# A change to a kernel

A Trainium2 kernel in raw Bass. Each change is traced through the code before it is run; then its result is given, and at the end why.

## The inputs

The reference program's inputs, by name, type and shape:

~~~text
x: float32 [128, 512]
src: int32 [2176]
dst: int32 [2176]
L0_gnn_W: float32 [8, 512, 64]
L0_gnn_a: float32 [8, 128, 1]
L0_ffn_r_w1: float32 [512, 128]
L0_ffn_r_b1: float32 [128]
L0_ffn_r_w2: float32 [128, 3]
L0_ffn_r_b2: float32 [3]
L0_ffn_wq0: float32 [512, 512]
L0_ffn_wk0: float32 [512, 512]
L0_ffn_wv0: float32 [512, 512]
L0_ffn_wo0: float32 [512, 512]
L0_ffn_wq1: float32 [512, 512]
L0_ffn_wk1: float32 [512, 256]
L0_ffn_wv1: float32 [512, 256]
L0_ffn_wo1: float32 [512, 512]
L0_ffn_wq2: float32 [512, 512]
L0_ffn_wk2: float32 [512, 64]
L0_ffn_wv2: float32 [512, 64]
L0_ffn_wo2: float32 [512, 512]
L1_gnn_norm1_g: float32 [512]
L1_gnn_norm1_b: float32 [512]
L1_gnn_norm2_g: float32 [512]
L1_gnn_norm2_b: float32 [512]
L1_gnn_W_conv: float32 [512, 512]
L1_gnn_b_conv: float32 [512]
L1_gnn_Wq: float32 [512, 512]
L1_gnn_Wk: float32 [512, 512]
L1_gnn_Wv: float32 [512, 512]
L1_gnn_Wo: float32 [512, 512]
L1_gnn_proj: float32 [256, 64]
L1_ffn_w_q: float32 [512, 512]
L1_ffn_keys: float32 [8, 256, 2, 32]
L1_ffn_weight_down_embed: float32 [2048, 512]
L1_ffn_weight_up_embed: float32 [2048, 512]
L2_gnn_virt_h: float32 [1, 512]
L2_gnn_virt_edge_index: int32 [2, 1]
L2_gnn_Wq: float32 [512, 512]
L2_gnn_Wk: float32 [512, 512]
L2_gnn_Wv: float32 [512, 512]
L2_gnn_bn_gamma: float32 [512]
L2_gnn_bn_beta: float32 [512]
L2_ffn_gate_Wk: float32 [512, 512]
L2_ffn_gate_bk: float32 [512]
L2_ffn_expert_queries: float32 [8, 512]
L2_ffn_Wqkv: float32 [8, 1536, 512]
L2_ffn_bqkv: float32 [8, 1536]
L2_ffn_Wo: float32 [8, 512, 512]
L2_ffn_bo: float32 [8, 512]
L2_ffn_g1: float32 [8, 512]
L2_ffn_be1: float32 [8, 512]
L2_ffn_W1: float32 [8, 64, 512]
L2_ffn_bf1: float32 [8, 64]
L2_ffn_W2: float32 [8, 512, 64]
L2_ffn_bf2: float32 [8, 512]
L2_ffn_g2: float32 [8, 512]
L2_ffn_be2: float32 [8, 512]
L3_gnn_W1: float32 [512, 512]
L3_gnn_b1: float32 [512]
L3_gnn_W2: float32 [512, 512]
L3_gnn_b2: float32 [512]
L3_gnn_W3: float32 [512, 512]
L3_gnn_b3: float32 [512]
L3_ffn_router_w: float32 [512, 8]
L3_ffn_router_b: float32 [8]
L3_ffn_Wi: float32 [8, 512, 2048]
L3_ffn_Wh: float32 [8, 512, 2048]
L3_ffn_b: float32 [8, 2048]
L3_ffn_Wo: float32 [8, 512, 512]
L3_ffn_bo: float32 [8, 512]
~~~

## The kernel

This version passes the check below. Parts that the changes do not touch are left out, as marked.

~~~python
from contextlib import ExitStack
import concourse.bass as bass
from concourse import mybir
F32 = mybir.dt.float32
BF16 = mybir.dt.bfloat16
I32 = mybir.dt.int32
U32 = mybir.dt.uint32
ALU = mybir.AluOpType
ACT = mybir.ActivationFunctionType
AX = mybir.AxisListType
P = 128
D = 512
CH = D // P
H = 8
DH = D // H
# ... lines 16 to 21 stand in the diff
KV_BANKS = (0, 1, 2, 6)
KEYS = 256
TOPK = 16
PICKS = TOPK * TOPK
SEARCH_STEPS = 6
PICK_STEPS = 5
PICK_LAG = 2
E = 8
F2 = 64
# ... lines 31 to 37 stand in the diff
    "conv": ("conv_h_projected", 1), "perf_wo": ("perf_o_projected", 2),
# ... lines 39 to 45 stand in the diff
STEPS = {
    "gat_tensor_steps": [("gat_ht_projected", 2), ("gat_s_projected", 1), ("edges_counted", 1), ("gat_scored", 2),
                         ("gat_h_projected", 1), ("gat_prob_transposed", 2), ("gat_attended", 1)],
    "gat_vector_steps": [("one_hot_ready", 2), ("gat_lr_ready", 3), ("counts_ready", 1), ("gat_max_ready", 2),
# ... lines 50 to 54 left out
    "route_vector_steps": [("route_rows_ready", 1), ("route_mean_ready", 1), ("route_hidden_ready", 1), ("route_logits_ready", 1),
                           ("route_selected", 1), ("gcn_deg_ready", 1), ("adjacency_ready", 2), ("mean_sd_ready", 1),
                           ("gcn_sd_ready", 1)],
# ... lines 58 to 103 left out
LAST = len(L2_STEPS) - 1
# ... lines 105 to 111 left out
L2_LANDED = {(kind, p): 16 * sum(used == slot for _, _, used in L2_LOADS[:n + 1])
             for n, (kind, p, slot) in enumerate(L2_LOADS)}
# ... lines 114 to 123 left out
def build(nc, A, out):
    ctx = ExitStack()
    signals = {}
    def sig(name):
        name = STEP_BASE.get(name, (name, 0))[0]
        if name not in signals:
            signals[name] = ctx.enter_context(nc.semaphore(name))
        return signals[name]
    def at(name, value):
        return sig(name), STEP_BASE.get(name, (name, 0))[1] + value
    with ctx:
        def sb(name, shape, dt=F32):
            return ctx.enter_context(nc.sbuf_tensor(name, shape, dt))
        ps = ctx.enter_context(nc.psum_tensor("ps", [P, 8, 512], F32))
# ... lines 138 to 141 left out
        erows = sb("erows", [P, 2, 5, D])
        r_w1 = erows[:, 1, 0, :].rearrange("p (c n) -> p c n", c=CH)
        r_w2 = sb("r_w2", [P, 3])
# ... lines 145 to 151 stand in the diff
        bf1 = sb("bf1", [2 * F2, E])
# ... lines 153 to 159 stand in the diff
        lstm_hb = sb("lstm_hb", [P, E * 16])
        lstm_bo = sb("lstm_bo", [E, D])
        ident = sb("ident", [P, P])
# ... lines 163 to 165 left out
        ones = sb("ones", [P, P])
# ... lines 167 to 173 left out
        gat_cap = sb("gat_cap", [P, P])
        mean_sd = sb("mean_sd", [P, P])
        gcn_sd = sb("gcn_sd", [P, P])
# ... lines 177 to 183 left out
        y_t = sb("y_t", [P, CH, P])
        z_t = sb("z_t", [P, CH, P])
# ... lines 186 to 191 left out
        ctxv = sb("ctxv", [P, D])
# ... lines 193 to 200 left out
        ln_st = sb("ln_st", [P, 9])
        half_st = sb("half_st", [P, 15])
        part_st = sb("part_st", [P, 27])
        ln_mv = sb("ln_mv", [P, 2])
        ln_rstd = sb("ln_rstd", [P, 1])
# ... lines 206 to 211 left out
        nmax_s = sb("nmax_s", [P, H])
        rsum = sb("rsum", [P, H])
        rinv = sb("rinv", [P, H])
# ... lines 215 to 220 stand in the diff
        r_top = sb("r_top", [1, 8])
        selected = sb("selected", [1, 8], U32)
        small = sb("small", [P, 32])
# ... lines 224 to 252 left out
        for n, name in enumerate(DENSE):
            so_far[n % SLOTS] += 32 if name == "peer_tables" else 16
            landed[name] = so_far[n % SLOTS]
        def slot(name):
            return dense[:, DENSE.index(name) % SLOTS, :]
# ... lines 258 to 261 left out
        def perf_block(w, a):
            r = slice(DH * a, DH * a + DH)
# ... lines 264 to 267 left out
        hd = ctxv[:, :].rearrange("p (g a d) -> p g a d", g=4, a=2)
# ... lines 269 to 309 left out
        def _(sp):
            def load_dense(name):
                n = DENSE.index(name)
                if n >= SLOTS:
                    done, value = DENSE_USED[DENSE[n - SLOTS]]
                    sp.wait_ge(*at(done, value))
                s = sig(f"dense_landed{n % SLOTS}")
                if name == "peer_tables":
                    sp.dma_start(peer_down, A["peer_down"][:, :, 0:PICKS]).then_inc(s, 16)
                    sp.dma_start(peer_up, A["peer_up"][0:PICKS, :].rearrange("(c p) n -> p c n", p=P)).then_inc(s, 16)
                elif name == "l0_W":
                    sp.dma_start(slot(name)[:, 0:CH * D // 2], A[name][:, 0:CH * D // 2]) \
                        .then_inc(sig("gat_w_first_landed"), 16)
                    sp.dma_start(slot(name)[:, CH * D // 2:], A[name][:, CH * D // 2:]).then_inc(s, 16)
                else:
                    sp.dma_start(slot(name), A[name].rearrange("p c n -> p (c n)")).then_inc(s, 16)
            def load_l2(kind, p, e):
                slot = L2_SLOT[kind, p]
                sp.dma_start(l3_rows(slot), A[f"l2_w{kind}"][e]).then_inc(sig(f"weights_landed{slot}"), 16)
            def load_l2_small(e, u):
                sp.dma_start(ew1[:, u], A["l2_w1"][e]).then_inc(sig(f"l2_small_landed{u}"), 16)
                sp.dma_start(ew2[:, u], A["l2_w2"][e]).then_inc(sig(f"l2_small_landed{u}"), 16)
            def load_l2_rows(e, u):
                sp.dma_start(erows[:, u], A["l2_rows"][e].rearrange("(a r) n -> a r n", a=1)
                             .broadcast_to([P, 5, D])).then_inc(sig(f"l2_rows_landed{u}"), 16)
            def load_pair_small(experts):
                for a, e in enumerate(experts):
                    sp.dma_start(ew1[:, a], A["l2_w1"][e]).then_inc(sig("l2_small_landed0"), 16)
                    sp.dma_start(ew2_pair[token_half[a], :], A["l2_w2"][e][0:F2]).then_inc(sig("l2_small_landed0"), 16)
            def load_pair_rows(experts):
                for a, e in enumerate(experts):
                    r = token_half[a]
                    sp.dma_start(erows[:, a, BV, :], A["l2_rows"][e][BV:BV + 1].broadcast_to([P, D])) \
                        .then_inc(sig("l2_rows_landed0"), 16)
                    sp.dma_start(erows[r, 0, 1:5, :], A["l2_rows"][e][1:5].rearrange("(a r) n -> a r n", a=1)
                                 .broadcast_to([DH, 4, D])).then_inc(sig("l2_rows_landed0"), 16)
                    sp.dma_start(bf2_rows[r, :], A["l2_w2"][e][F2:F2 + 1].broadcast_to([DH, D])) \
                        .then_inc(sig("l2_rows_landed0"), 16)
            def load_lstm(e, j, slot):
                sp.dma_start(l3_rows(slot), A["l3_w"][e][j]).then_inc(sig(f"weights_landed{slot}"), 16)
            sp.dma_start(x[:], A["x"]).then_inc(sig("x_landed"), 16)
            load_dense("l0_W")
            sp.dma_start(attn_a, A["gat_a"]).then_inc(sig("gat_a_landed"), 16)
            for n in range(3):
                sp.dma_start(gqa_wq_all[:, n, :], A["gqa_wq"][n]).then_inc(sig("gqa_wq_landed"), 16)
            for tile, name in ((r_w1[:], "r_w1"), (r_w2[:], "r_w2"), (r_b1[:], "r_b1")):
                sp.dma_start(tile, A[name]).then_inc(sig("router_landed"), 16)
            sp.dma_start(r_b2[:], A["r_b2"]).then_inc(sig("router_landed"), 16)
            for n in range(3):
                sp.dma_start(gqa_wk_all[:, n, :], A["gqa_wk"][n]).then_inc(sig("gqa_wk_landed"), 16)
            for name in DENSE[1:SLOTS]:
                load_dense(name)
            sp.dma_start(cols[:], A["cols"]).then_inc(sig("params_landed"), 16)
            sp.dma_start(proj_t[0:DH], A["proj_t"]).then_inc(sig("params_landed"), 16)
            sp.dma_start(proj_t[DH:P], A["proj_t"]).then_inc(sig("params_landed"), 16)
# ... lines 365 to 367 left out
            for tile, name in ((gqa_wv, "wv"), (gqa_wo, "wo")):
                sp.dma_start(tile.rearrange("p c n -> p (c n)"), A[f"gqa_{name}"][variant]) \
                    .then_inc(sig(f"gqa_{name}_landed"), 16)
            for tile, name in ((keys_t[:], "keys_t"), (bqk[:], "bqk"), (bf1[:], "bf1"), (eq_t[:], "eq_t"),
# ... lines 372 to 378 stand in the diff
            sp.wait_ge(*at("residual_summed", 2))
            for kind in "qkvo":
                load_l2(kind, 0, 0)
# ... lines 382 to 463 left out
            load_l2_small(e7, 1)
            sp.wait_ge(*at("l2_o_projected", 12))
            load_lstm(0, 2, 2)
# ... lines 467 to 473 stand in the diff
                return sp.value_load(order[0:1, r:r + 1], min_val=0, max_val=E - 1)
            r1 = expert_of_rank(LSTM_RANKS[1][0])
            load_lstm(r1, 0, 4)
# ... lines 477 to 515 left out
            load_lstm(r2, 0, 2)
            sp.wait_ge(*at("l3_gates_projected", 11))
            load_lstm(r2, 1, 4)
            sp.wait_ge(*at("l3_gates_projected", 12))
# ... lines 520 to 526 stand in the diff
            sp.wait_ge(*at("out_written", 16))
        @block.gpsimd
        def _(pool):
            pool.memset(ident[:], 0.0).then_inc(sig("pool_cleared"), 1)
            pool.memset(gat_r[:], 0.0).then_inc(sig("pool_cleared"), 1)
            pool.memset(minus_half[:], -0.5).then_inc(sig("const_ready"), 1)
            pool.memset(ones[:], 1.0).then_inc(sig("const_ready"), 1)
            pool.iota(iota_i[:], pattern=[[1, P]], base=0, channel_multiplier=0).then_inc(sig("iota_ready"), 1)
            pool.wait_ge(*at("pool_cleared", 2))
            pool.affine_select(out=ident[:], in_=ident[:], compare_op=ALU.not_equal, fill=1.0, base=0,
                               pattern=[[-1, P]], channel_multiplier=1).then_inc(sig("const_ready"), 1)
            pool.wait_ge(*at("const_ready", 3))
            for p0 in (0, 32):
                if p0:
                    pool.wait_ge(*at("gat_r_ready", 1))
                pool.affine_select(out=gat_r[p0:p0 + H], in_=gat_r[p0:p0 + H], compare_op=ALU.not_equal,
# ... lines 543 to 545 left out
            def layer_norm_rstd(k):
                pool.wait_ge(*at("ln_var_ready", k + 1))
                pool.tensor_tensor(ln_rstd[:], ln_mv[:, 1:2], minus_half[:, 0:1], ALU.pow).then_inc(sig("ln_rstd_ready"), 1)
# ... lines 549 to 561 left out
            def head_sums(h):
# ... lines 563 to 565 left out
                pool.tensor_tensor(peer_all[:, h % 4, :].rearrange("p (i j) -> p i j", i=TOPK),
                                   topv[:, h % 4, :].unsqueeze(2).broadcast_to([P, TOPK, TOPK]),
                                   topif[:, h % 4, :].unsqueeze(1).broadcast_to([P, TOPK, TOPK]), ALU.add) \
                    .then_inc(sig("peer_sum_ready"), 1)
            def diagonal(k):
# ... lines 571 to 573 left out
                pool.tensor_scalar(x1_t[:, 0, :], ident[:], pickinv[:, 2 * k:2 * k + 1], None, ALU.mult) \
# ... lines 575 to 586 left out
            pool.affine_select(out=upper, in_=ones[:], compare_op=ALU.is_gt, fill=0.0, base=0,
# ... lines 588 to 597 left out
            def inner_norms(t, first):
                pool.wait_ge(*at("l2_var_ready", t * 2 + first))
                pool.tensor_tensor(ln_rstd[:], ln_mv[:, 1:2], minus_half[:, 0:1], ALU.pow).then_inc(sig("l2_rstd_ready"), 1)
            pool.wait_ge(*at("y_ready", 12))
# ... lines 602 to 621 left out
            pool.wait_ge(*at("x_updated", 6))
# ... lines 623 to 625 left out
        @block.scalar
        def _(act):
            for tile, name in ((src_i[:], "src"), (dst_i[:], "dst")):
                act.dma_start(tile, A[name]).then_inc(sig("edges_landed"), 16)
# ... lines 630 to 636 stand in the diff
            def exps(scores_max, done, n, scale, halves=range(2)):
                for a in halves:
                    act.wait_ge(*at(scores_max, n * 2 + (a + 1)))
                    for g in range(4):
                        s = 4 * a + g
                        last = nc.scalar.activation(prob[:, s, :], ps[:, 3 + a, g * P:(g + 1) * P], ACT.Exp,
                                                    bias=nmax_s[:, s:s + 1], scale=scale, accum_out=rsum[:, s:s + 1])
                    last.then_inc(sig(done), 1)
            layer_norm_t(0)
            for half in range(2):
                act.wait_ge(*at("gat_ht_projected", half + 1))
                nc.scalar.copy(qk_t[:, 2 * half:2 * half + 2, :].rearrange("p c n -> p (c n)"), ps[:, half, 0:2 * P]) \
                    .then_inc(sig("gat_ht_ready"), 1)
            for h in range(H):
                if h % 4 == 0:
                    act.wait_ge(*at("gat_max_ready", h // 4 + 1))
                nc.scalar.activation(prob[:, h, :], prob[:, h, :], ACT.Exp, bias=nmax[:, h:h + 1],
                                     accum_out=rsum[:, h:h + 1]).then_inc(sig("gat_prob_ready"), 1)
            act.wait_ge(*at("gat_prob_transposed", 2))
            nc.scalar.copy(prob_t[:, 4:8, :].rearrange("p h n -> p (h n)"), bank(6)).then_inc(sig("gat_prob_t_ready1"), 1)
            act.wait_ge(*at("gat_out_ready", 1))
            nc.scalar.activation(t1[:], ctxv[:], ACT.Exp, bias=small[:, 0:1], accum_out=small[:, 1:2]) \
                .then_inc(sig("gat_exp_ready"), 1)
            layer_norm_t(1)
            act.wait_ge(*at("route_logits_ready", 1))
            nc.scalar.activation(r_p[0:1, 0:3], r_p[0:1, 0:3], ACT.Exp, bias=small[0:1, 0:1], accum_out=small[0:1, 1:2]) \
# ... lines 663 to 666 left out
            for m in range(CH):
                nc.scalar.copy(gqa_wk[:, m].rearrange("p c n -> p (c n)"),
# ... lines 669 to 671 left out
            nc.scalar.copy(qk_t[:, 0:CH, :].rearrange("p c n -> p (c n)"), bank(0)).then_inc(sig("gqa_q_ready"), 1)
            exps("gqa_max_ready", "gqa_exps_ready", 0, DH ** -0.5)
            act.wait_ge(*at("gqa_prob_transposed", 2))
            nc.scalar.copy(prob_t[:, 4:8, :].rearrange("p h n -> p (h n)"), bank(7)).then_inc(sig("gqa_prob_t_ready1"), 1)
            act.wait_ge(*at("gqa_attended", 1))
            nc.scalar.copy(ctx_t[:].rearrange("p c n -> p (c n)"), bank(4)).then_inc(sig("gqa_ctx_t_ready"), 1)
            layer_norm_t(2)
            act.wait_ge(*at("perf_qk_projected", 1))
            nc.scalar.mul(ctxv[:], bank(0), DH ** -0.25).then_inc(sig("perf_qk_ready"), 1)
            act.wait_ge(*at("perf_blocks_cleared", 1))
            act.wait_ge(*at("perf_qk_transposed", 1))
            for w in (1, 0):
                nc.scalar.copy(*perf_block(w, 0)).then_inc(sig("perf_t_ready_act"), 1)
            act.wait_ge(*at("perf_v_projected", 1))
            act.wait_ge(*at("v_cleared", 1))
            for a in range(2):
                r = slice(DH * a, DH * a + DH)
                last = nc.scalar.copy(pair_v[r, :, a, 0:DH],
# ... lines 690 to 699 left out
            nc.scalar.copy(ctxv[:], bank(3)).then_inc(sig("conv_h_ready"), 1)
            act.wait_ge(*at("perf_kv_done", 1))
            for k in (1, 3):
                nc.scalar.copy(kv_sb[:, k, :], ps[:, KV_BANKS[k], 0:4 * (DH + 1)]).then_inc(sig("perf_kv_ready_act"), 1)
            act.wait_ge(*at("perf_q_transposed", 1))
            nc.scalar.copy(prob_t[:, 4:8, :].rearrange("p h n -> p (h n)"), bank(5)).then_inc(sig("perf_q_t_ready1"), 1)
            act.wait_ge(*at("conv_mixed", 1))
            for c in range(CH):
                last = nc.scalar.activation(ctx_t[:, c, :], ps[:, 3, c * P:(c + 1) * P], ACT.Relu,
                                            bias=cols[:, BCONV, c:c + 1])
            last.then_inc(sig("conv_t_ready"), 1)
            act.wait_ge(*at("perf_ctx_transposed", 1))
            ctx_half(nc.scalar.copy, 1).then_inc(sig("perf_ctx_t_ready1"), 1)
# ... lines 713 to 721 left out
            def diagonal(k):
# ... lines 723 to 725 left out
                nc.scalar.mul(x1_t[:, 1, :], ident[:], pickinv[:, 2 * k + 1:2 * k + 2]).then_inc(sig("peer_diag_ready1"), 1)
            for h in range(H):
# ... lines 728 to 730 left out
                nc.scalar.activation(peer_exp[:, h % 4, :], peer_all[:, h % 4, :], ACT.Exp,
                                     bias=negbest[:, h % 4:h % 4 + 1]).then_inc(sig("peer_exp_ready"), 1)
                if h >= 2 and h % 2 == 0:
                    diagonal(h // 2 - 1)
                if h == 3:
                    act.wait_ge(*at("gate_folded", 1))
                    nc.scalar.copy(ctxv[0:E, :], ps[0:E, 0, :]).then_inc(sig("gate_fold_ready"), 1)
# ... lines 738 to 743 left out
            nc.scalar.copy(qk_t[:, 0:CH, :].rearrange("p c n -> p (c n)"), bank(0)).then_inc(sig("exph_q_ready"), 1)
# ... lines 745 to 749 left out
            nc.scalar.copy(heads_v[:, :, 0:DH], bank_heads(2)).then_inc(sig("exph_v_ready"), 1)
# ... lines 751 to 754 left out
            def q_bias(t, e):
                act.wait_ge(*at("l2_q_projected", t + 1))
                for c in range(CH):
                    last = nc.scalar.activation(qk_t[:, c, :], ps[:, 0, c * P:(c + 1) * P], ACT.Identity,
                                                bias=bqk[:, bass.ds(e * 8 + c, 1)])
                last.then_inc(sig("l2_q_ready"), 1)
            def pair_q_copies(t):
                g = L2_PAIRS[t]
                act.wait_ge(*at(f"l2_gathered{g}", 1))
                nc.scalar.copy(z_t[:].rearrange("p c n -> p (c n)"), bank(0)).then_inc(sig(f"l2_gathered_t{g}"), 1)
                act.wait_ge(*at("l2_q_projected", t + 1))
                nc.scalar.copy(ctxv[:], bank(0)).then_inc(sig(f"l2_q_rows_ready{g}"), 1)
            def prob_t_copy(t):
                act.wait_ge(*at("l2_prob_transposed", t * 2 + 2))
                nc.scalar.copy(prob_t[:, 4:8, :].rearrange("p h n -> p (h n)"), bank(6)).then_inc(sig("l2_prob_t_ready1"), 1)
            def step_attended(t, b):
                act.wait_ge(*at("l2_attended", t + 1))
                nc.scalar.copy(ctx_t[:].rearrange("p c n -> p (c n)"), bank(b)).then_inc(sig("l2_ctx_t_ready"), 1)
# ... lines 773 to 775 left out
            def step_hidden(t, experts):
                act.wait_ge(*at("l2_x1_transposed", t + 1))
                nc.scalar.copy(x1_t[:].rearrange("p c n -> p (c n)"), bank(7)).then_inc(sig("l2_x1_t_ready"), 1)
                act.wait_ge(*at("l2_h1_projected", t + 1))
                if len(experts) == 1:
                    nc.scalar.activation(h1_t[0:F2, :], ps[0:F2, 7, 0:P], ACT.Gelu, bias=bf1[0:F2, bass.ds(experts[0], 1)]) \
                        .then_inc(sig("l2_h1_ready"), 1)
                else:
                    for r, e in zip(token_half, experts):
                        last = nc.scalar.activation(h1_pair[r, :], ps[r, 7, 0:DH], ACT.Gelu, bias=bf1[r, bass.ds(e, 1)])
                    last.then_inc(sig("l2_h1_ready"), 1)
            def step_out(t):
                if t in L2_PAIRS:
                    act.wait_ge(*at(f"l2_h2_biased{L2_PAIRS[t]}", 1))
                    nc.scalar.activation(h2[:], h2[:], ACT.Gelu).then_inc(sig("l2_h2_ready"), 1)
                else:
                    act.wait_ge(*at("l2_h2_projected", t + 1))
                    nc.scalar.activation(h2[:], bank(7), ACT.Gelu).then_inc(sig("l2_h2_ready"), 1)
# ... lines 794 to 831 left out
            step_hidden(4, (e5, e6))
            prob_t_copy(5)
            step_out(4)
# ... lines 835 to 850 stand in the diff
            gate_tiles = (prob[:, 0:4, :], prob[:, 4:8, :], prob_t[:, 0:4, :])
            def dense_gate(n, j, e):
                bias, scale, first = ((lstm_hb, 0.5, 0), (lstm_b, 1.0, 8), (lstm_hb, 0.5, 12))[j]
# ... lines 854 to 856 left out
                for c in range(CH):
                    last = nc.scalar.activation(gate_tiles[j][:, c, :], ps[:, j, c * P:(c + 1) * P], ACT.Tanh,
                                                bias=bias[:, bass.ds(e * 16 + (first + c), 1)], scale=scale)
# ... lines 860 to 870 left out
            def gathered_copy(n):
                act.wait_ge(*at("l3_gathered", routed_before(n) + 1))
                nc.scalar.copy(gathered_t[n].rearrange("p c n -> p (c n)"), bank(5)).then_inc(sig("l3_gathered_t_ready"), 1)
            def routed_h_copy(n):
                act.wait_ge(*at("l3_h_transposed", routed_before(n) + 1))
                nc.scalar.copy(h_t[n % 2][:].rearrange("p c n -> p (c n)"), bank(6)).then_inc(sig("l3_h_t_ready"), 1)
# ... lines 877 to 907 left out
        def _(pe):
            def weights(name):
                pe.wait_ge(*at(f"dense_landed{DENSE.index(name) % SLOTS}", landed[name]))
            def keep_clock(b, times=8):
# ... lines 912 to 919 stand in the diff
                    last.then_inc(sig("y_transposed"), 1)
            def project_term(b, in_t, w, c):
                return pe.matmul(bank(b), in_t[:, c, :], w[:, c, :], start=(c == 0), stop=(c == CH - 1))
# ... lines 923 to 932 left out
            def scores(done):
                for g in range(4):
                    for a in range(2):
                        r = slice(DH * a, DH * a + DH)
# ... lines 937 to 940 left out
            def transpose_half(ready, done, n, a, b):
                pe.wait_ge(*at(ready, n * 2 + (a + 1)))
                for g in range(4):
                    last = pe.transpose(ps[:, b, g * P:(g + 1) * P], prob[:, 4 * a + g, :], ident[:])
# ... lines 945 to 954 left out
            def residual_first(banks, updated):
                pe.wait_ge(*at("x_updated", updated))
                for half, b in enumerate(banks):
                    pe.matmul(ps[:, b, 0:D // 2], ident[:], x[:, half * D // 2:(half + 1) * D // 2], start=True, stop=False)
            def residual_project(banks, in_t, w, chunks):
                for half, b in enumerate(banks):
# ... lines 961 to 963 left out
                    last.then_inc(sig("residual_summed"), 1)
            def residual_quarters(banks, updated):
                pe.wait_ge(*at("x_updated", updated))
                for c, b in enumerate(banks):
                    pe.matmul(ps[:, b, 0:P], ident[:], x[:, c * P:(c + 1) * P], start=True, stop=False)
            def residual_transposed(banks, first):
                for c, b in enumerate(banks):
                    pe.wait_ge(*at("bn_out_ready", first + c + 1))
                    pe.matmul(ps[:, b, 0:P], z_t[:, c, :], ident[:], start=False, stop=True) \
                        .then_inc(sig("residual_summed"), 1)
# ... lines 974 to 980 left out
            pe.wait_ge(*at("y_t_ready", 1))
# ... lines 982 to 1026 left out
            for c in range(CH):
                if c == 0:
                    pe.wait_ge(*at("route_rows_ready", 1))
                    pe.wait_ge(*at("ln_rstd_ready", 2))
# ... lines 1031 to 1034 left out
            pe.wait_ge(*at("router_landed", 64))
# ... lines 1036 to 1042 left out
            pe.transpose(ps[:, 5, 0:P], cnt_sd[:], ident[:]).then_inc(sig("counts_transposed"), 1)
            keep_clock(1, times=9)
            pe.wait_ge(*at("y_t_ready", 2))
# ... lines 1046 to 1055 left out
            pe.transpose(ps[:, 6, P:2 * P], gcn_ds[:], ident[:]).then_inc(sig("adjacency_transposed"), 1)
# ... lines 1057 to 1077 left out
            pe.wait_ge(*at("y_t_ready", 3))
            pe.wait_ge(*at("x_updated", 2))
# ... lines 1080 to 1091 left out
            transpose_rows(3, ctxv).then_inc(sig("perf_qk_transposed"), 1)
            project_term(1, x1_t, matrix("perf_wv"), 2)
            project_term(1, x1_t, matrix("perf_wv"), 3).then_inc(sig("perf_v_projected"), 1)
            pe.wait_ge(*at("params_landed", 48))
# ... lines 1096 to 1114 left out
            pe.transpose(ps[0:4, 2, P:2 * P], small[:, 4:8], ident[:]).then_inc(sig("perf_kmax_transposed"), 1)
# ... lines 1116 to 1120 left out
            project_term(3, z_t, matrix("conv"), 3).then_inc(sig("conv_h_projected"), 1)
# ... lines 1122 to 1131 left out
            for g in range(4):
                for m in range(2):
                    s = 2 * g + m
                    last = pe.transpose(ps[:, 4 + s // 4, s % 4 * P:(s % 4 + 1) * P],
                                        wide[:, 0, g * PERF_M + m * P:g * PERF_M + (m + 1) * P], ident[:])
# ... lines 1137 to 1139 left out
            for c in range(CH):
                last = pe.matmul(ps[:, 3, c * P:(c + 1) * P], ctxv[:, c * P:(c + 1) * P], mean_sd[:],
# ... lines 1142 to 1153 left out
            keep_clock(2, times=6)
            pe.wait_ge(*at("perf_ctx_ready", 1))
            for a in range(2):
                r = slice(DH * a, DH * a + DH)
                for g in range(4):
                    last = pe.matmul(ps[r, a, g * PERF_N:(g + 1) * PERF_N], ctxv[r, g * DH:(g + 1) * DH], ident[r, r],
                                     start=True, stop=True)
            last.then_inc(sig("perf_ctx_transposed"), 1)
            keep_clock(2, times=2)
# ... lines 1163 to 1169 left out
            keep_clock(6, times=12)
            residual_transposed((0, 1, 2, 4), 1 * CH)
            keep_clock(6, times=7)
            layer_norm_transpose(3)
            pe.wait_ge(*at("y_t_ready", 4))
            pe.wait_ge(*at("x_updated", 3))
            weights("peer_wq")
# ... lines 1177 to 1183 stand in the diff
                    last = pe.matmul(ps[:, 1 + r, q * KEYS:(q + 1) * KEYS], qk_t[rows, q, :], keys_t[rows, q, :],
                                     start=True, stop=True, tile_position=(32 * r, 0))
                last.then_inc(sig("peer_sim_ready"), 1)
# ... lines 1187 to 1193 left out
            for h in range(H):
# ... lines 1195 to 1201 left out
                if h == 2:
                    pe.wait_ge(*at("gate_fold_ready", 1))
                    for c in range(CH):
                        pe.transpose(ps[:, 0, c * E:(c + 1) * E], ctxv[0:E, c * P:(c + 1) * P], ident[0:E, 0:E])
                    for c in range(CH):
                        last = pe.matmul(ps[:, 0, CH * E:(CH + 1) * E], cols[:, GATEB, c:c + 1].broadcast_to([P, P]),
                                         eq_t[:, c, :], start=(c == 0), stop=(c == CH - 1))
                    last.then_inc(sig("gate_fold_transposed"), 1)
                if h in (2, 4):
                    keep_clock(5, times=10 if h == 2 else 3)
                if h == H - 2:
                    pe.wait_ge(*at("gate_m_ready", 1))
                    residual_first((0, 1), 3)
                if h == H - 1:
                    keep_clock(5, times=8)
# ... lines 1217 to 1223 left out
            for m in range(2):
                pe.wait_ge(*at("peer_weights_ready", m + 1))
                for half in range(2):
                    last = pe.matmul(ps[:, half, 0:D // 2], z_t[:, m, :], peer_up[:, m, half * D // 2:(half + 1) * D // 2],
                                     start=False, stop=(m == 1))
                    if m:
                        last.then_inc(sig("residual_summed"), 1)
            keep_clock(7, times=7)
            layer_norm_transpose(4)
            pe.wait_ge(*at("y_t_ready", 5))
            pe.wait_ge(*at("x_updated", 4))
            weights("exph_wq")
            project_t(0, y_t, matrix("exph_wq")).then_inc(sig("exph_q_projected"), 1)
            weights("exph_wk")
            project_t(1, y_t, matrix("exph_wk")).then_inc(sig("exph_k_projected"), 1)
# ... lines 1239 to 1260 left out
            transpose_rows(0, ctxv).then_inc(sig("exph_h_transposed"), 1)
# ... lines 1262 to 1266 left out
            pe.wait_ge(*at("y_t_ready", 6))
            pe.wait_ge(*at("x_updated", 5))
# ... lines 1269 to 1302 left out
            def pair_q(t):
# ... lines 1304 to 1306 left out
                on_halves(0, z_t, [l2_w("q", p) for p in L2_STEPS[t]]).then_inc(sig("l2_q_projected"), 1)
            def turn_q(t):
                pe.wait_ge(*at(f"l2_q_rows_ready{L2_PAIRS[t]}", 1))
                transpose_rows(0, ctxv).then_inc(sig(f"l2_q_turned{L2_PAIRS[t]}"), 1)
# ... lines 1311 to 1337 left out
            def step_attend(t, b):
                pe.wait_ge(*at("l2_v_ready", L2_STEPS[t][-1] + 1))
                if b == 7 and t:
                    pe.wait_ge(*at("l2_h2_ready", t))
# ... lines 1342 to 1425 left out
            for c in range(CH):
                last = pe.matmul(ps[:, 5, 0:E], y_t[:, c, :], gate_m[:, c, :], start=(c == 0), stop=(c == CH - 1))
# ... lines 1428 to 1432 left out
            pe.matmul(ps[:, 5, 8:16], ones[:], mask8, start=True, stop=True)
# ... lines 1434 to 1450 left out
            for k in range(2):
                pe.transpose(ps[:, 1, k * P:(k + 1) * P], scatter_rows[:, k * P:(k + 1) * P], ident[:])
            pe.transpose(ps[0:E, 1, 2 * P:3 * P], gated[:], ident[:]).then_inc(sig("l2_gates_turned"), 1)
# ... lines 1454 to 1458 left out
            keep_clock(1, times=2)
# ... lines 1460 to 1463 left out
            keep_clock(1, times=6)
            pe.wait_ge(*at("l2_expert_added", 5))
            pe.matmul(bank(2), scatter[:, P:2 * P], pair_rows[1], start=False, stop=True).then_inc(sig("l2_mixed"), 1)
            x1_transposes(5)
            keep_clock(1, times=3)
# ... lines 1469 to 1505 stand in the diff
                    pe.wait_ge(*at("l3_gate_ready", 3 * (n - 1) + j + 1))
            def weights_landed(n, j):
                for slots in LSTM_SLOTS[n]:
                    pe.wait_ge(*at(f"weights_landed{slots[j]}", 16 * loads_until(n, slots[j])))
            def routed_biases(n):
# ... lines 1511 to 1514 left out
                for j in range(3):
                    r = slice(32 * j, 32 * j + E)
                    pe.matmul(bank(j), bias_choice[r, SLOT_STEP[n] * P:(SLOT_STEP[n] + 1) * P], bias_table[r, :],
                              start=True, stop=False)
            def column_halves(b, in_t, w, started):
                tiles = [(slice(DH * a, DH * a + DH), w[a]) for a in range(2)] if len(w) == 2 else [(slice(0, P), w[0])]
# ... lines 1521 to 1525 left out
            def lstm_gates(n, gates=range(3)):
                if LSTM_STEPS[n] != DENSE_STEP:
                    routed_biases(n)
                for j in gates:
                    bank_taken(n, j)
                    weights_landed(n, j)
                    if LSTM_STEPS[n] == DENSE_STEP:
                        last = project_t(j, y_t, l3_w(n, j)[0])
# ... lines 1534 to 1592 left out
            pe.transpose(ps[0:E, 5, 0:P], gated[:], ident[:]).then_inc(sig("lstm_gated_transposed"), 1)
# ... lines 1594 to 1620 left out
        def _(dve):
            settle = dve.drain
            def layer_norm(k):
                settle()
                dve.bn_stats(ln_st[:, 0:6], x[:])
                settle()
                dve.bn_aggr(ln_mv[:], ln_st[:]).then_inc(sig("ln_var_ready"), 1)
                settle()
                dve.wait_ge(*at("ln_rstd_ready", k + 1))
                for half in (slice(0, D // 2), slice(D // 2, D)):
                    dve.tensor_scalar(y[:, half], x[:, half], ln_mv[:, 0:1], ln_rstd[:], ALU.subtract, ALU.mult) \
                        .then_inc(sig("y_ready"), 1)
            def layer_norm_routed(k):
# ... lines 1634 to 1636 left out
                dve.bn_aggr(ln_mv[:], ln_st[:]).then_inc(sig("ln_var_ready"), 1)
                settle()
                dve.tensor_scalar(t1[:], x[:], ln_mv[:, 0:1], None, ALU.subtract).then_inc(sig("route_rows_ready"), 1)
                settle()
                dve.wait_ge(*at("ln_rstd_ready", k + 1))
                for half in (slice(0, D // 2), slice(D // 2, D)):
                    dve.tensor_scalar(y[:, half], t1[:, half], ln_rstd[:], None, ALU.mult).then_inc(sig("y_ready"), 1)
            def residual_halves(banks):
                return [ps[:, b, 0:D // 2] for b in banks]
            def residual_norm(k, summed, parts, halves):
                stats = half_st if len(parts) == 2 else part_st
                for n, part in enumerate(parts):
                    dve.wait_ge(*at("residual_summed", summed + n + 1))
                    dve.bn_stats(stats[:, 6 * n:6 * n + 6], part)
                settle()
                dve.bn_aggr(ln_mv[:], stats[:]).then_inc(sig("ln_var_ready"), 1)
                settle()
                dve.wait_ge(*at("ln_rstd_ready", k + 1))
                shaped = lambda tile, half, src: tile[:, half * D // 2:(half + 1) * D // 2] if len(src.shape) == 2 else \
                    tile[:, half * D // 2:(half + 1) * D // 2].rearrange("p (b n) -> p b n", b=2)
                for half, src in enumerate(halves):
                    dve.tensor_scalar(shaped(y, half, src), src, ln_mv[:, 0:1], ln_rstd[:], ALU.subtract, ALU.mult) \
                        .then_inc(sig("y_ready"), 1)
                for half, src in enumerate(halves):
                    last = dve.tensor_copy(shaped(x, half, src), src)
                last.then_inc(sig("x_updated"), 1)
# ... lines 1663 to 1757 left out
            dve.tensor_reduce(small[:, 0:1], ctxv[:], AX.X, ALU.max, negate=True).then_inc(sig("gat_out_ready"), 1)
# ... lines 1759 to 1761 left out
            dve.scalar_tensor_tensor(x[:], t1[:], small[:, 2:3], x[:], ALU.mult, ALU.add).then_inc(sig("x_updated"), 1)
# ... lines 1763 to 1766 left out
            dve.wait_ge(*at("router_landed", 64))
# ... lines 1768 to 1803 left out
            dve.tensor_scalar(gcn_sd[:], ps[:, 6, P:2 * P], dis_col[:], None, ALU.mult).then_inc(sig("gcn_sd_ready"), 1)
# ... lines 1805 to 1819 left out
            dve.wait_ge(*at("y_t_ready", 3))
            dve.tensor_copy(x1_t[:].rearrange("p c (a n) -> p c a n", a=2),
                            y_t[:, :, 0:PERF_N].unsqueeze(2).broadcast_to([P, CH, 2, PERF_N])).then_inc(sig("perf_rows_ready"), 1)
            dve.wait_ge(*at("params_landed", 48))
# ... lines 1824 to 2017 left out
            def aggregate(stats):
                settle()
                dve.bn_aggr(ln_mv[:], stats).then_inc(sig("l2_var_ready"), 1)
# ... lines 2021 to 2049 left out
            def second_norm(t):
                u = t % 2
                dve.wait_ge(*at("l2_h2_ready", t + 1))
# ... lines 2053 to 2056 left out
            def add_expert(t, e):
# ... lines 2058 to 2060 left out
                dve.scalar_tensor_tensor(x[:] if t == LAST else acc[:], t1[:], rg[:], acc[:], ALU.mult, ALU.add) \
                    .then_inc(sig("x_updated" if t == LAST else "l2_expert_added"), 1)
            def keep_pair(t):
                second_norm(t)
                settle()
                dve.tensor_scalar(pair_rows[L2_PAIRS[t]], t1[:], ln_rstd[:], None, ALU.mult).then_inc(sig("l2_expert_added"), 1)
# ... lines 2067 to 2177 left out
            pair_h2_bias(4)
            keep_pair(4)
            first_norm(5)
# ... lines 2181 to 2200 stand in the diff
            dve.tensor_tensor(gate8[:], ps[:, 6, 0:E], router_b[:], ALU.add)
            settle()
            top2()
# ... lines 2204 to 2209 left out
            dve.scalar_tensor_tensor(keys8[:, 1:E], ps[:, 6, 9:16], 8.0, iota_f[:, 1:E], ALU.mult, ALU.subtract)
# ... lines 2211 to 2299 left out
            lstm_add(5, gate8[:, bass.ds(second, 1)]).then_inc(sig("x_updated"), 1)
def lay_out(inputs):
    import numpy as np
    a = {k: np.asarray(v) for k, v in inputs.items()}
    def by_partition(w):
        s = w.shape
        w = w.reshape(*s[:-2], s[-2] // P, P, s[-1])
        return np.moveaxis(w, -3, -2)
    def columns(w):
        return np.moveaxis(w.reshape(*w.shape[:-1], -1, P), -1, 0)
    swap = lambda w: np.swapaxes(w, -1, -2)
    o = {"x": a["x"], "src": a["src"].reshape(P, -1), "dst": a["dst"].reshape(P, -1)}
    o["l0_W"] = by_partition(a["L0_gnn_W"].transpose(1, 0, 2).reshape(D, D)) \
        .reshape(P, CH, CH, P).swapaxes(1, 2).reshape(P, CH * D)
    gat_a = np.zeros((H, DH, F2), np.float32)
    for h in range(H):
        gat_a[h, :, h], gat_a[h, :, 32 + h] = a["L0_gnn_a"][h, 0:DH, 0], a["L0_gnn_a"][h, DH:, 0]
    o["gat_a"] = by_partition(gat_a.reshape(D, F2))
    for k in ("wq", "wk", "wv", "wo"):
        stack = np.stack([np.repeat(w.reshape(D, -1, DH), D // w.shape[1], axis=1).reshape(D, D)
                          for w in (a[f"L0_ffn_{k}{n}"] for n in range(3))])
        w = by_partition(stack)
        if k in ("wq", "wk"):
            w = w.reshape(3, P, CH, CH, P).swapaxes(2, 3)
        o[f"gqa_{k}"] = w.reshape(3, P, CH * D)
    o["r_w1"] = by_partition(a["L0_ffn_r_w1"])
    o["r_w2"] = a["L0_ffn_r_w2"]
    o["r_b1"] = a["L0_ffn_r_b1"].reshape(P, 1)
    o["r_b2"] = a["L0_ffn_r_b2"].reshape(1, 3)
# ... lines 2329 to 2333 left out
    o["keys_t"] = a["L1_ffn_keys"].reshape(2, 4, KEYS, 2, 32).transpose(3, 1, 4, 0, 2).reshape(2, P, 2, KEYS)
# ... lines 2335 to 2341 left out
    for n, k in enumerate("qkv"):
        o[f"l2_w{k}"] = qkv[..., n * D:(n + 1) * D].reshape(E, P, CH * D)
    o["l2_wo"] = by_partition(swap(a["L2_ffn_Wo"])).reshape(E, P, CH * D)
    o["l2_w1"] = by_partition(swap(a["L2_ffn_W1"]))
    o["l2_w2"] = np.concatenate([swap(a["L2_ffn_W2"]), a["L2_ffn_bf2"][:, None, :]], axis=1)
    o["l2_rows"] = np.stack([a["L2_ffn_bqkv"][:, 2 * D:], a["L2_ffn_bo"], a["L2_ffn_g1"], a["L2_ffn_be1"],
                             a["L2_ffn_g2"]], axis=1)
    o["bqk"] = columns(a["L2_ffn_bqkv"][:, 0:2 * D]).reshape(P, -1)
    o["bf1"] = np.concatenate([swap(a["L2_ffn_bf1"])] * 2)
# ... lines 2351 to 2357 stand in the diff
    o["l3_w"] = np.stack([wi[..., 0:D], wi[..., 2 * D:3 * D], wi[..., 3 * D:4 * D], by_partition(a["L3_ffn_Wo"])], axis=1) \
        .reshape(E, 4, P, CH * D)
    b = a["L3_ffn_b"].reshape(E, 4, D)
    o["l3_btab"] = b[:, (0, 2, 3)].swapaxes(0, 1)
    o["lstm_b"] = columns(a["L3_ffn_b"]).reshape(P, -1)
# ... lines 2363 to 2369 stand in the diff
    from concourse.bass_utils import run_bass_kernel_spmd
    nc = bacc.Bacc("TRN2", target_bir_lowering=False, num_devices=1)
    arrays, aps = {}, {}
# ... lines 2373 to 2379 left out
~~~

## The check

Each version is built for the chip and then run in the instruction-level simulator with its race detector on. The run must end, and the outputs must be finite and agree with the reference within bounds. A version can fail by a data race, a semaphore race, a deadlock, NaN or inf, wrong values, a read of memory that it has not written, or a refusal by the build. The simulator fills memory that was never written with NaN and refuses most reads of bytes that still belong to an earlier tile.

## Change 1, to the kernel above

~~~diff
--- before.py
+++ after.py
@@ -16,6 +16,7 @@
 EDGES_PER_PARTITION = 2176 // P
 EPS = 1e-5
 SUBLAYERS = 8
+NORMS_OF_ROWS = (0, 1, 2, 3, 4, 5, 7)
 PERF_N = 64
 PERF_M = 256
 PERF_EPS = 1e-6
@@ -31,7 +32,7 @@
 NEG = -3.0e38
 GAT_NEG = -9000000000000000.0
 BV, BO, G1, BE1, G2 = range(5)
-N1G, N1B, N2G, N2B, BCONV, BNG, BNB, GATEB, GCNB1, GCNB2 = range(10)
+N1G, N1B, N2G, N2B, BCONV, BNG, BNB, GATEB = range(8)
 DENSE_USED = {
     "l0_W": ("gqa_k_projected", 1),
     "perf_wq": ("perf_qk_projected", 1), "perf_wk": ("perf_qk_projected", 1), "perf_wv": ("perf_v_projected", 1),
@@ -39,7 +40,7 @@
     "peer_wq": ("peer_q_projected", 2), "peer_tables": ("residual_summed", 8),
     "exph_wq": ("exph_q_projected", 1), "exph_wk": ("exph_k_projected", 1), "exph_wv": ("exph_v_projected", 1),
     "gate_wk": ("gate_folded", 1),
-    "gcn_w1": ("gcn_h_projected", 2), "gcn_w2": ("gcn_h_projected", 4), "gcn_w3": ("gcn_h_projected", 6),
+    "gcn_w1": ("gcn_h_projected", 2), "gcn_w2": ("gcn_h_projected", 4), "gcn_w3": ("residual_summed", 14),
 }
 DENSE = list(DENSE_USED)
 SLOTS = 6
@@ -145,7 +146,7 @@
         r_b1 = sb("r_b1", [P, 1])
         r_b2 = sb("r_b2", [1, 3])
         attn_a = erows[:, 1, 1, 0:CH * F2].rearrange("p (c n) -> p c n", c=CH)
-        cols = sb("cols", [P, 10, CH])
+        cols = sb("cols", [P, 8, CH])
         proj_t = sb("proj_t", [P, PERF_M])
         keys_t = sb("keys_t", [P, 2, KEYS])
         bqk = sb("bqk", [P, E * 8])
@@ -153,7 +154,6 @@
         eq_t = sb("eq_t", [P, CH, E])
         gate_m = sb("gate_m", [P, CH + 1, E])
         be2 = sb("be2", [E, D])
-        gcn_b3 = sb("gcn_b3", [P, D])
         router_w = sb("router_w", [P, CH, E])
         router_b = sb("router_b", [P, E])
         lstm_b = sb("lstm_b", [P, E * 16])
@@ -215,6 +215,8 @@
         s_cat = sb("s_cat", [P, 40])
         gat_l = sb("gat_l", [40, P])
         gat_r = sb("gat_r", [40, H, P])
+        gcn_rows = [gat_r[r:r + 1].rearrange("p h n -> p (h n)")[:, k * D:(k + 1) * D] for r, k in ((0, 0), (0, 1), (32, 0))]
+        gcn_scaled = gat_cap[:]
         r_mean = sb("r_mean", [P, CH])
         r_hcol = sb("r_hcol", [P, 1])
         r_p = sb("r_p", [1, 8])
@@ -372,7 +374,8 @@
                                (be2[:], "be2"), (router_w[:], "router_w"), (lstm_b[:], "lstm_b"),
                                (lstm_bo[:], "lstm_bo")):
                 sp.dma_start(tile, A[name][0] if name == "keys_t" else A[name]).then_inc(sig("late_params_landed"), 16)
-            sp.dma_start(gcn_b3[:], A["gcn_b3"].broadcast_to([P, D])).then_inc(sig("late_params_landed"), 16)
+            for k, row in enumerate(gcn_rows):
+                sp.dma_start(row, A["gcn_b"][k:k + 1]).then_inc(sig("gcn_rows_landed"), 16)
             sp.dma_start(router_b[:], A["router_b"].broadcast_to([P, E])).then_inc(sig("late_params_landed"), 16)
             load_l2_rows(0, 0)
             load_dense(DENSE[SLOTS])
@@ -467,7 +470,7 @@
             sp.wait_ge(*at("l2_expert_added", 5))
             for j in range(3):
                 sp.dma_start(bias_table[32 * j:32 * j + E, :], A["l3_btab"][j]).then_inc(sig("l3_bias_table_landed"), 16)
-            sp.wait_ge(*at("gcn_h_projected", 6))
+            sp.wait_ge(*at("residual_summed", 14))
             sp.wait_ge(*at("x_updated", 6))
             sp.wait_ge(*at("router_order_ready", 1))
             def expert_of_rank(r):
@@ -520,7 +523,7 @@
             load_lstm(r2, 2, 5)
             sp.wait_ge(*at("l3_o_projected", 3))
             load_lstm(r2, 3, 0)
-            for s, value in (("router_landed", 64), ("params_landed", 48), ("late_params_landed", 160)):
+            for s, value in (("router_landed", 64), ("params_landed", 48), ("late_params_landed", 144), ("gcn_rows_landed", 48)):
                 sp.wait_ge(*at(s, value))
             sp.wait_ge(*at("x_updated", SUBLAYERS))
             sp.dma_start(out, acc[:]).then_inc(sig("out_written"), 16)
@@ -630,7 +633,7 @@
             act.preload_act_table(ACT.Exp)
             def layer_norm_t(k):
                 for half in range(2):
-                    act.wait_ge(*at("y_transposed", 2 * k + half + 1))
+                    act.wait_ge(*at("y_transposed", 2 * NORMS_OF_ROWS.index(k) + half + 1))
                     last = nc.scalar.copy(y_t[:, 2 * half:2 * half + 2, :].rearrange("p c n -> p (c n)"),
                                           ps[:, 7 - half, 0:2 * P])
                 last.then_inc(sig("y_t_ready"), 1)
@@ -835,16 +838,12 @@
             step_attended(5, 0)
             step_hidden(5, (e7,))
             step_out(5)
-            layer_norm_t(6)
             for k in range(3):
-                act.wait_ge(*at("gcn_h_projected", 2 * k + 1))
-                nc.scalar.copy(ctxv[:, 0:D // 2], ps[:, 0, 0:D // 2]).then_inc(sig("gcn_h_ready0"), 1)
+                act.wait_ge(*at("gcn_mixed", 2 * k + 1))
+                nc.scalar.copy(z_t[:, 0:2, :].rearrange("p c n -> p (c n)"), ps[:, 1, 0:D // 2]).then_inc(sig("gcn_z_ready0"), 1)
                 if k < 2:
-                    act.wait_ge(*at("gcn_mixed", 2 * k + 1))
-                    for c in range(2):
-                        last = nc.scalar.activation(z_t[:, c, :], ps[:, 1, c * P:(c + 1) * P], ACT.Relu,
-                                                    bias=cols[:, GCNB1 + k, c:c + 1])
-                    last.then_inc(sig("gcn_z_ready0"), 1)
+                    act.wait_ge(*at("gcn_h_projected", 2 * k + 1))
+                    nc.scalar.activation(ctxv[:, 0:D // 2], ps[:, 4 + 2 * k, 0:D // 2], ACT.Relu).then_inc(sig("gcn_h_ready0"), 1)
             layer_norm_t(7)
             act.wait_ge(*at("router_max_ready", 1))
             nc.scalar.activation(gate8[:], gated[:], ACT.Exp, bias=small[:, 0:1]).then_inc(sig("router_exp_ready"), 1)
@@ -912,8 +911,9 @@
                 for _ in range(times):
                     pe.matmul(ps[:, b, 3 * P:4 * P], ident[:], ident[:], start=True, stop=True)
             def layer_norm_transpose(k):
+                n = NORMS_OF_ROWS.index(k)
                 for half in range(2):
-                    pe.wait_ge(*at("y_ready", 2 * k + half + 1))
+                    pe.wait_ge(*at("y_ready", 2 * n + half + 1))
                     for c in range(2):
                         f = (2 * half + c) * P
                         last = pe.transpose(ps[:, 7 - half, c * P:(c + 1) * P], y[:, f:f + P], ident[:])
@@ -1177,7 +1177,7 @@
             project_t(0, y_t, matrix("peer_wq"), chunks=2).then_inc(sig("peer_q_projected"), 1)
             project_t(5, y_t, matrix("peer_wq"), chunks=2, first=2).then_inc(sig("peer_q_projected"), 1)
             pe.wait_ge(*at("peer_q_ready", 1))
-            pe.wait_ge(*at("late_params_landed", 160))
+            pe.wait_ge(*at("late_params_landed", 144))
             for r in range(4):
                 rows = slice(32 * r, 32 * r + 32)
                 for q in range(2):
@@ -1469,37 +1469,41 @@
             step_h1(5)
             keep_clock(1, times=2)
             step_h2(5)
-            keep_clock(1, times=26)
-            layer_norm_transpose(6)
-            pe.wait_ge(*at("y_t_ready", 7))
-            pe.wait_ge(*at("gcn_sd_ready", 1))
+            gcn_out = ((4, 5), (6, 7), (0, 3))
+            pe.wait_ge(*at("gcn_rows_landed", 48))
+            for k in (0, 2, 1):
+                for half, b in enumerate(gcn_out[k]):
+                    if b == 7:
+                        pe.wait_ge(*at("l2_h2_ready", LAST + 1))
+                    pe.matmul(ps[:, b, 0:D // 2], ones[32 * (k // 2):32 * (k // 2) + 1, :],
+                              gcn_rows[k][:, half * D // 2:(half + 1) * D // 2], start=True, stop=False)
+            keep_clock(1, times=11)
+            pe.wait_ge(*at("x_updated", 6))
+            for half, b in enumerate(gcn_out[2]):
+                pe.matmul(ps[:, b, 0:D // 2], ident[:], x[:, half * D // 2:(half + 1) * D // 2], start=False, stop=False)
+            keep_clock(1, times=3)
             for k in range(3):
+                for half in range(2):
+                    pe.wait_ge(*at(f"gcn_h_ready{half}", k) if k else at("gcn_centred", half + 1))
+                    if k == 0 and half == 0:
+                        pe.wait_ge(*at("gcn_scaled_ready", 1))
+                    for c in (2 * half, 2 * half + 1):
+                        last = pe.matmul(ps[:, 1 + half, c % 2 * P:(c % 2 + 1) * P],
+                                         (ctxv if k else y)[:, c * P:(c + 1) * P], gcn_sd[:] if k else gcn_scaled,
+                                         start=True, stop=True)
+                    last.then_inc(sig("gcn_mixed"), 1)
                 weights(f"gcn_w{k + 1}")
-                for half in range(2):
+                for half, b in enumerate(gcn_out[k]):
                     for c in range(CH):
-                        if k and half == 0 and c % 2 == 0:
-                            pe.wait_ge(*at(f"gcn_z_ready{c // 2}", k))
-                        last = pe.matmul(ps[:, 2 * half, 0:D // 2], (z_t if k else y_t)[:, c, :],
+                        if half == 0 and c % 2 == 0:
+                            pe.wait_ge(*at(f"gcn_z_ready{c // 2}", k + 1))
+                        last = pe.matmul(ps[:, b, 0:D // 2], z_t[:, c, :],
                                          matrix(f"gcn_w{k + 1}")[:, c, half * D // 2:(half + 1) * D // 2],
-                                         start=(c == 0), stop=(c == CH - 1))
-                    last.then_inc(sig("gcn_h_projected"), 1)
-                if k == 2:
-                    pe.wait_ge(*at("gcn_x_ready", 1))
-                    residual_first((1, 3), 6)
-                for half in range(2):
-                    pe.wait_ge(*at(f"gcn_h_ready{half}", k + 1))
-                    if k < 2:
-                        for c in range(2):
-                            last = pe.matmul(ps[:, 1 + 2 * half, c * P:(c + 1) * P],
-                                             ctxv[:, (2 * half + c) * P:(2 * half + c + 1) * P], gcn_sd[:],
-                                             start=True, stop=True)
-                    else:
-                        last = pe.matmul(ps[:, 1 + 2 * half, 0:D // 2], gcn_sd[:], ctxv[:, half * D // 2:(half + 1) * D // 2],
-                                         start=False, stop=True)
-                    last.then_inc(sig("gcn_mixed" if k < 2 else "residual_summed"), 1)
+                                         start=False, stop=(c == CH - 1))
+                    last.then_inc(sig("gcn_h_projected" if k < 2 else "residual_summed"), 1)
             keep_clock(7, times=7)
             layer_norm_transpose(7)
-            pe.wait_ge(*at("y_t_ready", 8))
+            pe.wait_ge(*at("y_t_ready", 7))
             pe.wait_ge(*at("x_updated", 7))
             def bank_taken(n, j):
                 if n:
@@ -2181,20 +2185,23 @@
             dve.wait_ge(*at("l2_mixed", 1))
             dve.tensor_tensor(acc[:], acc[:], bank(2), ALU.add)
             add_expert(5, e7)
-            layer_norm(6)
-            settle()
-            dve.tensor_tensor(x[:], x[:], gcn_b3[:], ALU.add).then_inc(sig("gcn_x_ready"), 1)
-            settle()
+            settle()
+            dve.bn_stats(ln_st[:, 0:6], x[:])
+            settle()
+            dve.bn_aggr(ln_mv[:], ln_st[:]).then_inc(sig("ln_var_ready"), 1)
+            settle()
+            for half in (slice(0, D // 2), slice(D // 2, D)):
+                dve.tensor_scalar(y[:, half], x[:, half], ln_mv[:, 0:1], None, ALU.subtract).then_inc(sig("gcn_centred"), 1)
+            dve.wait_ge(*at("ln_rstd_ready", 7))
+            dve.tensor_scalar(gcn_scaled, gcn_sd[:], ln_rstd[:], None, ALU.mult).then_inc(sig("gcn_scaled_ready"), 1)
             for k in range(3):
-                dve.wait_ge(*at("gcn_h_projected", 2 * k + 2))
-                dve.tensor_copy(ctxv[:, D // 2:], ps[:, 2, 0:D // 2]).then_inc(sig("gcn_h_ready1"), 1)
+                dve.wait_ge(*at("gcn_mixed", 2 * k + 2))
+                dve.tensor_copy(z_t[:, 2:4, :].rearrange("p c n -> p (c n)"), ps[:, 2, 0:D // 2]).then_inc(sig("gcn_z_ready1"), 1)
                 if k < 2:
-                    dve.wait_ge(*at("gcn_mixed", 2 * k + 2))
-                    for c in range(2):
-                        last = dve.tensor_scalar(z_t[:, 2 + c, :], ps[:, 3, c * P:(c + 1) * P],
-                                                 cols[:, GCNB1 + k, 2 + c:3 + c], 0.0, ALU.add, ALU.max)
-                    last.then_inc(sig("gcn_z_ready1"), 1)
-            residual_norm(7, 12, residual_halves((1, 3)), residual_halves((1, 3)))
+                    dve.wait_ge(*at("gcn_h_projected", 2 * k + 2))
+                    dve.tensor_scalar(ctxv[:, D // 2:], ps[:, 5 + 2 * k, 0:D // 2], 0.0, None, ALU.max) \
+                        .then_inc(sig("gcn_h_ready1"), 1)
+            residual_norm(7, 12, residual_halves((0, 3)), residual_halves((0, 3)))
             dve.tensor_scalar(lstm_hb[:], lstm_b[:], 0.5, None, ALU.mult).then_inc(sig("lstm_hb_ready"), 1)
             dve.memset(keys8[:, 0:1], -1000.0)
             dve.wait_ge(*at("router_scored", 1))
@@ -2351,7 +2358,7 @@
     o["be2"] = a["L2_ffn_be2"]
     for n in range(3):
         o[f"gcn_w{n + 1}"] = by_partition(a[f"L3_gnn_W{n + 1}"])
-    o["gcn_b3"] = a["L3_gnn_b3"].reshape(1, D)
+    o["gcn_b"] = np.stack([a[f"L3_gnn_b{n + 1}"] for n in range(3)])
     o["router_w"] = by_partition(a["L3_ffn_router_w"])
     o["router_b"] = a["L3_ffn_router_b"].reshape(1, E)
     wi = by_partition(a["L3_ffn_Wi"])
@@ -2363,7 +2370,7 @@
     o["lstm_bo"] = a["L3_ffn_bo"]
     o["cols"] = columns(np.stack([a[k] for k in (
         "L1_gnn_norm1_g", "L1_gnn_norm1_b", "L1_gnn_norm2_g", "L1_gnn_norm2_b", "L1_gnn_b_conv",
-        "L2_gnn_bn_gamma", "L2_gnn_bn_beta", "L2_ffn_gate_bk", "L3_gnn_b1", "L3_gnn_b2")]))
+        "L2_gnn_bn_gamma", "L2_gnn_bn_beta", "L2_ffn_gate_bk")]))
     return {k: np.ascontiguousarray(w) for k, w in o.items()}
 def kernel(**inputs):
     import concourse.bacc as bacc
~~~

### Trace

1. Hunks in diff order.
 - `NORMS_OF_ROWS` is added; `N1G...` shrinks to 8 names; `gcn_w3`'s user becomes `("residual_summed", 14)`.
 - `cols` goes [P,10,CH] to [P,8,CH]; `gcn_b3` is dropped.
 - `gcn_rows` views `gat_r`; `gcn_scaled` views `gat_cap`.
 - SP: three row DMAs on `gcn_rows_landed`; the LSTM load wait and the tail waits change.
 - ACT: `layer_norm_t` index; the GCN loop now copies bank 1 to `z_t` and applies Relu from banks 4, 6 to `ctxv`.
 - PE: `layer_norm_transpose` index; late params 144; GCN rewritten over banks 0-7.
 - DVE: norm 6 split into centring and a scaled adjacency; loop over bank 2 and banks 5, 7; residual banks (0, 3).
 - `lay_out`: `gcn_b` is [3, 512]; two columns are dropped from `cols`.

2. Late parameter count. The tuple list holds keys_t, bqk, bf1, eq_t, be2, router_w, lstm_b, lstm_bo: 8 transfers, and `router_b` makes 9, so 9*16 = 144. The old list had 10, 160. Both printed waits say 144. The row DMAs give 3*16 = 48, matching both `("gcn_rows_landed", 48)` waits.

3. Do the row DMAs hit `gat_r` while the GAT layer still reads it? Per partition `gat_r` has 8*128 = 1024 floats; rows are partition 0 [0:512], partition 0 [512:1024], partition 32 [0:512]. They are disjoint and inside 40 partitions. In SP order they follow the `gqa_wv`/`gqa_wo` loads, which index `[variant]`, a runtime value the router yields after the first GAT layer updated `x`. The lines forming `variant` are left out, but its value cannot exist before the GAT scores are consumed. No later printed line uses `gat_r`.

4. Operands of the bias matmuls. `ones[32*(k//2):...+1, :]` starts at partition 0, 0, 32 for k = 0, 1, 2; `gcn_rows[k]` starts at 0, 0, 32. Both operands share a partition, K=1, output 128 x 256 floats, 1 KiB inside one bank. The row tiles at 0 and 32 write different banks: k=0 into 4,5, k=2 into 0,3, k=1 into 6,7. The Trainium skill's PSUM page objects only to different row tiles in one bank at once. The following `ident` matmul into bank 0 takes all 128 rows, so it shares the rows of the K=1 tile rather than running beside it; matmuls complete in order.

5. Are banks 0, 3-7 free when the bias is written, earlier than the old code's `y_ready` wait? PE has issued `step_h2(5)` after needing h1, hence ACT's Gelu of step 5, the `x1_t` copy, the x1 rows from DVE, and the O projection. ACT's earlier score, probability and attended copies precede that Gelu in its queue. DVE's first norm of step 5 precedes the x1 transposes. The one later ACT reader is `step_out(5)`, `activation(h2[:], bank(7), ...)`; the wait `l2_h2_ready, LAST + 1` = 6 stands before bank 7, and k=1 comes last. DVE's late read of `bank(2)` is not in a bias bank and finishes before x_updated 6. The body of `first_norm` is left out.

6. Accumulation flags. Each bank gets one `start=True` (bias), then for (0,3) an identity matmul on `x` with start=False, then four weight matmuls with start=False. The keep_clock calls between use bank 1; mixing uses banks 1 and 2 with start=True. Nobody clears the bits of banks 0, 3-7 midway. The last keep_clock(7) comes after PE waited `gcn_h_ready1` 2, so bank 7 was already read.

7. Loop trips.
 - k=0: PE waits gcn_centred 1 and gcn_scaled_ready 1, writes bank 1, mixed=1; gcn_centred 2, bank 2, mixed=2. ACT waits 1, DVE waits 2; z_ready0/1 = 1. PE waits z_ready0 1, then z_ready1 1 at c=2, writes bank 4 (projected 1), bank 5 (projected 2). ACT waits 1 and DVE 2, filling the `ctxv` halves, h_ready = 1.
 - k=1: PE waits h_ready0/1 of 1; mixed 3, 4; banks 6, 7; projected 3, 4. ACT reads bank 4+2=6, DVE 5+2=7.
 - k=2: waits of 2; mixed 5, 6; z_ready 3; banks 0, 3; residual_summed 13, 14.
 The `gcn_w1` and `gcn_w2` entries of `DENSE_USED` name 2 and 4, both reached; no printed wait asks for 6 any more.

8. Reuse inside the loop. `z_t` is rewritten only after mixed 3, which in matmul order follows all k=0 weight matmuls. `ctxv` is rewritten after projected 3, past the k=1 mixing reads. Bank 1 at k=1 follows z_ready0 1, bank 2 follows z_ready1 1. None is open.

9. Norm 6 counters. Six norms give y_ready 12; norm 7 gives 13, 14; index(7)=6 makes PE wait 13, 14 and ACT wait y_transposed 13, 14. `y_t_ready` becomes 7, and PE waits 7. `ln_var_ready` still increments in the inline norm, so `ln_rstd_ready` 7 and later 8 remain; Pool's calls are left out but their counts are unchanged.

10. DVE hazards. settle stands between `add_expert` and bn_stats, bn_stats and bn_aggr, bn_aggr and centring. `ln_rstd` comes from Pool after the wait. PE lost `gcn_sd_ready`, though k>=1 reads `gcn_sd`: DVE wrote it far earlier, with drains before `gcn_scaled_ready`, which PE waits on. Closed there.

11. Values. `y` chunk as lhsT against `gcn_scaled` gives sum over m of (x-mean)[m,f]*rstd[m]*A[m,n], the same as mixing normalised rows. Mixing before the weights is associative, the bias is added before Relu, and the final bank holds x + b3 + mix*W3. DVE reads (0,3), matching `gcn_out[2]`. Removing `x += gcn_b3` loses nothing, since the bias enters by matmul.

12. SP's LSTM gate. It waits residual_summed 14, after the last `gcn_w3` read, then x_updated 6. PE gates into banks 0-2 wait x_updated 7, after DVE read banks 0 and 3. SBUF shrinks by about 2 KiB per partition; semaphores rise by two (three new names, `gcn_x_ready` gone), and the total cannot be formed.

13. Weighing. The riskiest access is the early bias write into bank 7, closed by `l2_h2_ready` 6, with the other banks resting on the h1 chain. What remains is unprinted: a stale count or a later user of `gat_cap`. No printed fault exists, so the forecast is a pass.

Verdict before the run: it passes the check (chance of passing: 79 in 100).

### Result

The version passed the check. It also gave the right result on a Trainium2 chip.

## Why change 1 passed

A near version failed with a data race:

~~~text
PsumBankConflict: PSUM bank conflict (core 0): DVE READ(ps) and the earlier PE WRITE(ps) both use PSUM bank 7, partitions 0-31, and nothing orders them: the earlier instruction is PE instruction #1183 and engine DVE is only synchronized with PE instructions through #1176.
Prior Instruction I-3181 :  PE Matmult out=[dt.float32@ps_set+3968:[[4096, 128], [1, 128]]] in=[dt.float32@ident_set:[[128, 128], [1, 128]], dt.float32@ident_set:[[128, 128], [1, 128]]] start_tensor_calc=True stop_tensor_calc=True tile_size=(128, 128) tile_position=(0, 0) 
[cut]
~~~

From that version to this one:

~~~diff
--- before.py
+++ after.py
@@ -844,5 +844,5 @@
                 if k < 2:
                     act.wait_ge(*at("gcn_h_projected", 2 * k + 1))
-                    nc.scalar.activation(ctxv[:, 0:D // 2], ps[:, 4 * k, 0:D // 2], ACT.Relu).then_inc(sig("gcn_h_ready0"), 1)
+                    nc.scalar.activation(ctxv[:, 0:D // 2], ps[:, 4 + 2 * k, 0:D // 2], ACT.Relu).then_inc(sig("gcn_h_ready0"), 1)
             layer_norm_t(7)
             act.wait_ge(*at("router_max_ready", 1))
@@ -1470,7 +1470,7 @@
             keep_clock(1, times=2)
             step_h2(5)
-            gcn_out = ((0, 3), (4, 5), (6, 7))
+            gcn_out = ((4, 5), (6, 7), (0, 3))
             pe.wait_ge(*at("gcn_rows_landed", 48))
-            for k in range(3):
+            for k in (0, 2, 1):
                 for half, b in enumerate(gcn_out[k]):
                     if b == 7:
@@ -2200,7 +2200,7 @@
                 if k < 2:
                     dve.wait_ge(*at("gcn_h_projected", 2 * k + 2))
-                    dve.tensor_scalar(ctxv[:, D // 2:], ps[:, 3 + 2 * k, 0:D // 2], 0.0, None, ALU.max) \
+                    dve.tensor_scalar(ctxv[:, D // 2:], ps[:, 5 + 2 * k, 0:D // 2], 0.0, None, ALU.max) \
                         .then_inc(sig("gcn_h_ready1"), 1)
-            residual_norm(7, 12, residual_halves((6, 7)), residual_halves((6, 7)))
+            residual_norm(7, 12, residual_halves((0, 3)), residual_halves((0, 3)))
             dve.tensor_scalar(lstm_hb[:], lstm_b[:], 0.5, None, ALU.mult).then_inc(sig("lstm_hb_ready"), 1)
             dve.memset(keys8[:, 0:1], -1000.0)
~~~

The easiest place to break is bank 7 after the GCN loop. PE issues `keep_clock(7, times=7)` straight after its last weight matmuls, with no wait on DVE. So no DVE read of bank 7 may still be open there.

`gcn_out = ((4, 5), (6, 7), (0, 3))` keeps this right. Bank 7 belongs to k=1. DVE reads it as `ps[:, 5 + 2 * k, 0:D // 2]` and raises `gcn_h_ready1` to 2. PE waits for that 2 at k=2, before `keep_clock`. The final sums lie in banks 0 and 3, which `residual_halves((0, 3))` reads while PE clocks bank 7.

The near version put k=2 in `(6, 7)` and read `residual_halves((6, 7))`. Its message names a matmul of `ident` with `ident` at `ps_set+3968`; 3968 = 7*512 + 384, the `3 * P` column of `keep_clock` in bank 7. DVE was synchronised through #1176 and the write is #1183, seven later: likely the last of the seven, against `residual_norm`'s read. Its columns lie outside the 256 read, yet the check and the PSUM skill page both count by bank and partitions. The page calls such an overlap a hardware error; the near version on a chip is not run.

The trace in hindsight. Step 6 decided it: "The last keep_clock(7) comes after PE waited `gcn_h_ready1` 2, so bank 7 was already read." That is the protection the near version lacked, though step 13 ranks the early bias write as riskier. Step 12 adds that DVE reads banks 0 and 3 at the end. 

Step 5 rested on the left-out bodies of `step_h2` and `first_norm`, step 3 on the left-out forming of `variant`, step 9 on left-out Pool calls, and step 12 on an unformed semaphore total. Step 8 did not test earlier readers of `z_t` and `ctxv` at k=0. The pass settles these for the simulator's check; the chip run shows only a right result.

To carry over. When a change moves accumulators to other PSUM banks, check every clock-keeping matmul after them: its bank must have no DVE or ACT read still open, even at other columns.
